# A change to a kernel

A Trainium2 kernel in Tile for eight cores. Each change is traced through the code before it is run; then its result is given, and at the end why.

## The inputs

From the reference program:

~~~python
kernel_name = 'mk_decoder_preln_d1_seqx_r4_385c3f'
~~~

The reference program's inputs, by name, type and shape, before any split over the cores:

~~~text
x: bfloat16 [8, 256, 512]
ctx_2048: bfloat16 [8, 256, 512]
L0_attn_Wq: bfloat16 [512, 512]
L0_attn_bq: bfloat16 [512]
L0_attn_Wk: bfloat16 [512, 512]
L0_attn_bk: bfloat16 [512]
L0_attn_Wv: bfloat16 [512, 512]
L0_attn_bv: bfloat16 [512]
L0_attn_Wo: bfloat16 [512, 512]
L0_attn_bo: bfloat16 [512]
L0_xattn_ssm_kernel: bfloat16 [32, 512]
L0_xattn_D: bfloat16 [32]
L0_ffn_w_router: bfloat16 [8, 512]
L0_ffn_w1: bfloat16 [8, 352, 512]
L0_ffn_w2: bfloat16 [8, 512, 352]
L0_ffn_w3: bfloat16 [8, 352, 512]
~~~

## The kernel

This version passes the check below.

~~~python
import math
import ml_dtypes
import numpy as np
import concourse.bass as bass
from concourse import mybir
from concourse.libnrt import ArmIdentity, PhysicalAddress, get_dma_mask_from_physical
BF = mybir.dt.bfloat16
F32 = mybir.dt.float32
ALU = mybir.AluOpType
ACT = mybir.ActivationFunctionType
AX = mybir.AxisListType
H, D, E = 16, 32, 512
NX, FE = 8, 352
CAP = 64
OFF = [0, 8, 15, 21, 26, 30, 33, 35, 36]
def input_shard_spec():
    batch = (("core_a", "core_b", "hbm"), None, None)
    return {"x": batch, "ctx_2048": batch}
def _slopes():
    start = 2 ** (-(2 ** -(math.log2(H) - 3)))
    return [start * start**i for i in range(H)]
def _aug_rows():
    bf = ml_dtypes.bfloat16
    a = np.zeros((128, 4, 2, 128), np.float32)
    sl = np.asarray(_slopes(), np.float32)
    for g in range(4):
        for c in range(4):
            a[32 * g + c, c] = 1.0
            a[32 * g + 4 + c, c] = 1.0
            rest = (sl[4 * c + g] * np.arange(256, dtype=np.float32)).reshape(2, 128)
            for r in range(3):
                term = rest.astype(bf).astype(np.float32)
                a[32 * g + 8 + r, c] = term
                rest = rest - term
    return a.astype(bf)
def kernel(tc, ins, outs):
    nc = tc.nc
    out = outs[0]
    slopes = _slopes()
    from contextlib import ExitStack
    with ExitStack() as es:
        cst = es.enter_context(tc.tile_pool(name="cst", bufs=1))
        wts = es.enter_context(tc.tile_pool(name="wts", bufs=1))
        big = es.enter_context(tc.tile_pool(name="big", bufs=1))
        wk = es.enter_context(tc.tile_pool(name="wk", bufs=2))
        sm = es.enter_context(tc.tile_pool(name="sm", bufs=4))
        dr = es.enter_context(tc.tile_pool(name="dr", bufs=1, space=bass.MemoryType.DRAM))
        pp = es.enter_context(tc.tile_pool(name="pp", bufs=7, space=bass.MemoryType.PSUM))
        es.enter_context(tc.manual_schedule())
        def ps(shape=(128, 512), dt=F32, tag="ps"):
            return pp.tile(list(shape), dt, tag=tag, name=tag, bufs={"ps": 6, "acc": 2}[tag])
        xin = big.tile([128, 2, E], BF, name="xin", tag="xin")
        nc.sync.dma_start(out=xin[:, 0, :], in_=ins["x"][0, 0:128, :])
        nc.scalar.dma_start(out=xin[:, 1, :], in_=ins["x"][0, 128:256, :])
        wqkvo = {}
        def load_w(n):
            w = wts.tile([128, 4, E], BF, name=n, tag=n)
            nc.sync.dma_start_transpose(out=w[:], in_=ins["L0_attn_" + n][:, :])
            wqkvo[n] = w
        kern = big.tile([32, 640], BF, name="kern")
        dcol = big.tile([32, 1], BF, name="dcol")
        brow = cst.tile([1, 2, E], BF, name="brow")
        bqk8 = cst.tile([8, 128], BF, name="bqk8")
        wrow = cst.tile([8, E], BF, name="wrow")
        aug_d = nc.inline_tensor(_aug_rows(), name="aug_rows")
        aug = cst.tile([128, 4, 2, 128], BF, name="aug")
        load_w("Wq")
        for i, n in enumerate(("bq", "bk")):
            nc.scalar.dma_start(out=bqk8[4 * i : 4 * i + 4, :], in_=ins["L0_attn_" + n][:].rearrange("(c p) -> c p", p=128))
        nc.scalar.dma_start(out=kern[:, 128:640], in_=ins["L0_xattn_ssm_kernel"][:, :])
        nc.scalar.dma_start(out=dcol[:], in_=ins["L0_xattn_D"][:].rearrange("(h o) -> h o", o=1))
        load_w("Wk")
        ctxT = big.tile([128, 4, 256], BF, name="ctxT")
        nc.sync.dma_start_transpose(out=ctxT[:], in_=ins["ctx_2048"][0])
        load_w("Wv")
        for i, n in enumerate(("bv", "bo")):
            nc.sync.dma_start(out=brow[0:1, i, :], in_=ins["L0_attn_" + n][:].rearrange("(o e) -> o e", o=1))
        nc.sync.dma_start(out=aug[:], in_=aug_d[:, :, :, :])
        nc.sync.dma_start(out=wrow[:], in_=ins["L0_ffn_w_router"][:, :])
        dist = cst.tile([128, 384], F32, name="dist")
        nc.gpsimd.iota(dist[:, 0:128], pattern=[[1, 128]], base=0, channel_multiplier=0,
                       allow_small_or_imprecise_dtypes=True)
        nc.gpsimd.iota(dist[:, 128:384], pattern=[[1, 256]], base=0, channel_multiplier=0,
                       allow_small_or_imprecise_dtypes=True)
        nc.gpsimd.affine_select(out=dist[:, 0:128], in_=dist[:, 0:128], pattern=[[-1, 128]], compare_op=ALU.is_ge,
                                fill=-1e30, base=0, channel_multiplier=1)
        nc.gpsimd.affine_select(out=dist[:, 128:384], in_=dist[:, 128:384], pattern=[[-1, 256]], compare_op=ALU.is_ge,
                                fill=-1e30, base=128, channel_multiplier=1)
        ident = cst.tile([128, 128], BF, name="ident")
        nc.gpsimd.memset(ident[:], 1.0)
        nc.gpsimd.affine_select(out=ident[:], in_=ident[:], pattern=[[-1, 128]], compare_op=ALU.is_equal,
                                fill=0.0, base=0, channel_multiplier=1)
        flip = cst.tile([128, 128], BF, name="flip")
        nc.gpsimd.memset(flip[:], 1.0)
        nc.gpsimd.affine_select(out=flip[:], in_=flip[:], pattern=[[1, 128]], compare_op=ALU.is_equal,
                                fill=0.0, base=-127, channel_multiplier=1)
        cmask = cst.tile([128, 1, 128], BF, name="cmask")
        nc.gpsimd.memset(cmask[:], 0.0)
        before = cst.tile([128, 128], BF, name="before")
        slots = cst.tile([128, NX, CAP], BF, name="slots")
        onec = cst.tile([128, 1], BF, name="onec")
        zeros = cst.tile([128, 512], BF, name="zeros")
        nc.vector.memset(zeros[:], 0.0)
        mhalf = cst.tile([128, 1], F32, name="mhalf")
        nc.vector.memset(mhalf[:], -0.5)
        ones = cst.tile([1, 128], BF, name="ones")
        nc.vector.memset(ones[:], 1.0)
        mm = big.tile([128, 2, 4, 32], BF, name="mm")
        nc.vector.memset(mm[:], 0.0)
        nc.vector.memset(mm[:, :, :, 8:11], 1.0)
        nc.vector.memset(kern[:, 0:128], 0.0)
        bias = big.tile([128, H, 384], F32, name="bias", tag="bias")
        def bias_rows(h0, h1):
            for h in range(h0, h1):
                nc.vector.tensor_scalar(bias[:, h, :], dist[:], float(slopes[h]), None, ALU.mult)
        def fill(n):
            p = ps(tag="acc")
            for _ in range(n):
                nc.tensor.matmul(p[:], lhsT=zeros[:, 0:128], rhs=zeros[:], start=True, stop=True)
        class LN:
            def __init__(self, src, name, dst=None):
                self.src = src
                self.st = sm.tile([128, 6], F32, name="st", tag="st")
                self.mv = sm.tile([128, 2], F32, name="mv", tag="mv")
                self.ve = sm.tile([128, 1], F32, name="ve", tag="ve")
                self.rs = sm.tile([128, 1], F32, name="rs", tag="rs")
                self.y = wk.tile([128, E], BF, name=name, tag="lnout", bufs=2)[:] if dst is None else dst
            def stats(self):
                nc.vector.bn_stats(self.st[:], self.src)
                nc.vector.bn_aggr(self.mv[:], self.st[:])
                nc.vector.tensor_scalar(self.ve[:], self.mv[:, 1:2], 1e-5, None, ALU.add)
                nc.gpsimd.tensor_tensor(self.rs[:], self.ve[:], mhalf[:], ALU.pow)
                return self
            def apply(self):
                nc.vector.tensor_scalar(self.y, self.src, self.mv[:, 0:1], self.rs[:], ALU.subtract, ALU.mult)
                return self
            def transposed(self, dst):
                p = ps((128, 4, 128), BF)
                for c in range(4):
                    nc.tensor.transpose(p[:, c, :], self.y[:, c * 128 : (c + 1) * 128], ident[:])
                nc.scalar.copy(dst, p[:])
        xnT = big.tile([128, 4, 256], BF, name="xnT", tag="xnT")
        bias_rows(0, 4)
        fill(9)
        l0 = LN(xin[:, 0, :], "xn")
        l1 = LN(xin[:, 1, :], "xn")
        l0.stats()
        l1.stats()
        l0.apply()
        l1.apply()
        nc.gpsimd.affine_select(out=cmask[:, 0, :], in_=cmask[:, 0, :], pattern=[[1, 128]], compare_op=ALU.is_ge,
                                fill=-1e30, base=0, channel_multiplier=-1)
        va = big.tile([128, 2, H, 33], BF, name="va")
        nc.gpsimd.memset(va[:, :, :, 32:33], 1.0)
        nc.gpsimd.memset(before[:], 1.0)
        nc.gpsimd.affine_select(out=before[:], in_=before[:], pattern=[[1, 128]], compare_op=ALU.is_gt,
                                fill=0.0, base=0, channel_multiplier=-1)
        nc.gpsimd.iota(slots[:], pattern=[[0, NX], [1, CAP]], base=-128, channel_multiplier=0,
                       allow_small_or_imprecise_dtypes=True)
        nc.gpsimd.memset(onec[:], 1.0)
        l0.transposed(xnT[:, :, 0:128])
        l1.transposed(xnT[:, :, 128:256])
        scale = 1.0 / math.sqrt(D)
        bqkT = cst.tile([128, 8], F32, name="bqkT")
        p = ps((128, 8), BF)
        nc.tensor.transpose(p[:], bqk8[:], ident[0:8, 0:8])
        nc.vector.tensor_scalar(bqkT[:, 0:4], p[:, 0:4], scale, None, ALU.mult)
        nc.vector.tensor_copy(bqkT[:, 4:8], p[:, 4:8])
        nc.vector.tensor_add(kern[:, 128:129], kern[:, 128:129], dcol[:])
        kscr = dr.tile([32, 640], BF, name="kscr")
        nc.sync.dma_start(out=kscr[:, :], in_=kern[:])
        xp = big.tile([128, 2, E], BF, name="xp")
        for t in range(2):
            nc.sync.dma_start(out=xp[:, t, :],
                              in_=ins["x"][0, t * 128 : (t + 1) * 128].rearrange("(h j) e -> j h e", j=8))
        load_w("Wo")
        toep = big.tile([128, 16, 576], BF, name="toep", tag="toep")
        for p0 in (0, 8):
            for a in range(2):
                src = kscr[2 * p0 + a : 2 * p0 + a + 1, 1:513]
                src = bass.AP(tensor=src.tensor, offset=src.offset, ap=[[1, 64], [1280, 8], [1, 576]])
                nc.sync.dma_start(out=toep[64 * a : 64 * a + 64, p0 : p0 + 8, :], in_=src)
        wq, wkk, wv, wo = (wqkvo[n] for n in ("Wq", "Wk", "Wv", "Wo"))
        w13, w2c, w2pad = {}, {}, []
        def load_w13(e0):
            if e0 == 6:
                v = big.tile([128, 2, 4, 2 * FE], BF, name="w13_6", tag="toep")[:]
            else:
                v = wts.tile([128, 2, 4, 2 * FE], BF, name=f"w13_{e0}")[:]
            for a, n in enumerate(("L0_ffn_w1", "L0_ffn_w3")):
                nc.sync.dma_start_transpose(out=v[:, a], in_=ins[n][e0 : e0 + 2].rearrange("e f h -> (e f) h"))
            for e in (e0, e0 + 1):
                w13[e] = [v[:, a, :, (e - e0) * FE : (e - e0 + 1) * FE] for a in range(2)]
        def load_w2(e0, n):
            v = wts.tile([128, 3, n, E], BF, name=f"w2_{e0}")[:]
            rows = ins["L0_ffn_w2"][e0 : e0 + n].rearrange("e h f -> (e h) f")
            flat = v.rearrange("p a e f -> p a (e f)")
            nc.sync.dma_start_transpose(out=flat[:, 0:2], in_=rows[:, 0:256])
            nc.sync.dma_start_transpose(out=flat[:, 2:3], in_=rows[:, 224:352])
            for e in range(e0, e0 + n):
                w2c[e] = v[:, :, e - e0, :]
        def zero_pad(e0, n):
            for e in range(e0, e0 + n):
                nc.gpsimd.memset(w2c[e][0:32, 2, :], 0.0)
        load_w13(0)
        load_w2(0, 4)
        load_w13(2)
        load_w13(4)
        load_w2(4, 2)
        bias_rows(4, 16)
        qT = big.tile([128, 4, 256], BF, name="qT")
        kT = big.tile([128, 4, 256], BF, name="kT")
        def project(w, c2):
            p = ps((128, 2, 256))
            for cc in range(2):
                c = 2 * c2 + cc
                for k in range(4):
                    nc.tensor.matmul(p[:, cc, :], lhsT=w[:, k, c * 128 : (c + 1) * 128], rhs=xnT[:, k, :],
                                     start=(k == 0), stop=(k == 3), skip_group_check=True)
            return p
        kT2 = big.tile([128, 8, 8, 16], BF, name="kT2", tag="kT2")
        kv = big.tile([128, 8, 36, 16], BF, name="kv")
        y = big.tile([128, 4, 36, 32], BF, name="y")
        def flips():
            src = ctxT[:].rearrange("p l (h a i) -> p l h a i", a=2, i=8)
            for half in range(2):
                p = ps((128, 4, 16, 8))
                for a in range(2):
                    nc.tensor.matmul(p[64 * a : 64 * a + 64], lhsT=flip[:, 64 - 64 * half : 128 - 64 * half],
                                     rhs=src[:, :, :, a, :], start=True, stop=True, skip_group_check=True)
                for l in range(4):
                    nc.scalar.copy(kT2[:, 2 * l + half].rearrange("p i h -> p h i"), p[:, l])
        for c2 in range(2):
            p = project(wq, c2)
            for cc in range(2):
                c = 2 * c2 + cc
                nc.scalar.activation(qT[:, c, :], p[:, cc, :], ACT.Identity, bias=bqkT[:, c : c + 1], scale=scale)
        for c2 in range(2):
            p = project(wkk, c2)
            nc.vector.tensor_tensor(kT[:, 2 * c2 : 2 * c2 + 2, :], p[:],
                                    bqkT[:, 4 + 2 * c2 : 6 + 2 * c2].rearrange("p (c o) -> p c o", o=1)
                                    .to_broadcast([128, 2, 256]), ALU.add)
            if c2 == 0:
                flips()
        mneg = big.tile([128, 2, 4, 4], F32, name="mneg")
        mT = big.tile([128, 256], BF, name="mT")
        PT = big.tile([128, 3, 4, 4, 128], BF, name="PT", tag="PT")
        x1 = big.tile([128, 2, E], F32, name="x1")
        rm = {}
        def rm_mm(t, c0, g0):
            nk = 128 * (t + 1)
            cs = 4 // (t + 1)
            tiles = {g: ps((128, cs, nk)) for g in (g0, g0 + 1)}
            for cc in range(cs):
                for g in tiles:
                    r = slice(32 * g, 32 * g + 32)
                    nc.tensor.matmul(tiles[g][:, cc, :], lhsT=qT[r, c0 + cc, t * 128 : t * 128 + 128],
                                     rhs=kT[r, c0 + cc, 0:nk], start=True, stop=True, skip_group_check=True)
            rm[t, c0, g0] = tiles
        def rm_dve(t, c0, g0):
            nk = 128 * (t + 1)
            cs = 4 // (t + 1)
            for g, tile_ in rm.pop((t, c0, g0)).items():
                for cc in range(cs):
                    c = c0 + cc
                    h = 4 * c + g
                    junk = wk.tile([128, 256], BF, name="junk")
                    nc.vector.tensor_tensor_reduce(
                        out=junk[:, 0:nk], in0=tile_[:, cc, :],
                        in1=bias[:, h, 0:128] if t == 0 else bias[:, h, 128:384],
                        scale=-1.0, scalar=3.0e38, op0=ALU.add, op1=ALU.min,
                        accum_out=mneg[:, t, g, c : c + 1])
        def max_split(t):
            nc.vector.tensor_copy(mm[:, t, :, 0:4], mneg[:, t])
            nc.vector.tensor_tensor(mm[:, t, :, 4:8], mneg[:, t], mm[:, t, :, 0:4], ALU.subtract)
        def max_rows(t):
            p = ps((128, 128), BF)
            nc.tensor.transpose(p[:], mm[:, t].rearrange("p g r -> p (g r)"), ident[:])
            nc.scalar.copy(mT[:, t * 128 : t * 128 + 128], p[:])
        sc = {}
        def scores(t, kt, g0):
            qs = slice(t * 128, t * 128 + 128)
            tiles = {g: ps((128, 4, 128)) for g in (g0, g0 + 1)}
            if kt == t:
                for g in tiles:
                    nc.tensor.matmul(tiles[g][:], lhsT=ident[:], rhs=cmask[:].to_broadcast([128, 4, 128]),
                                     start=True, stop=False, skip_group_check=True)
            for c in range(4):
                for g in tiles:
                    r = slice(32 * g, 32 * g + 32)
                    nc.tensor.matmul(tiles[g][:, c, :], lhsT=kT[r, c, kt * 128 : kt * 128 + 128],
                                     rhs=qT[r, c, qs], start=(kt != t and c == 0), stop=False, skip_group_check=True)
            sc[t, kt, g0] = tiles
        def expo(t, kt, g0):
            qs = slice(t * 128, t * 128 + 128)
            tiles = sc.pop((t, kt, g0))
            for c in range(4):
                for g in tiles:
                    r = slice(32 * g, 32 * g + 32)
                    nc.tensor.matmul(tiles[g][:, c, :], lhsT=aug[r, c, kt, :],
                                     rhs=mT[r, qs], start=False, stop=True, skip_group_check=True)
            for g in tiles:
                nc.scalar.activation(PT[:, t + kt, g], tiles[g][:], ACT.Exp)
        def v_proj(t):
            p = ps(tag="acc")
            nc.tensor.matmul(p[:], lhsT=ones[:], rhs=brow[0:1, 0, :], start=True, stop=False)
            for k in range(4):
                nc.tensor.matmul(p[:], lhsT=xnT[:, k, t * 128 : (t + 1) * 128], rhs=wv[:, k, :],
                                 start=False, stop=(k == 3))
            nc.scalar.copy(va[:, t, :, 0:32], p[:].rearrange("p (h d) -> p h d", d=32))
        pv, oo = {}, {}
        def pv_mm(t):
            for hb in range(2):
                p = pv[t, hb] = ps((128, 8, 33))
                for hh in range(8):
                    h = 8 * hb + hh
                    c, g = h // 4, h % 4
                    for kt in range(t + 1):
                        nc.tensor.matmul(p[:, hh, :], lhsT=PT[:, t + kt, g, c, :], rhs=va[:, kt, h, :],
                                         start=(kt == 0), stop=(kt == t), skip_group_check=True)
        def pv_norm(t):
            o = oo[t] = wk.tile([128, E], BF, name="o")
            for hb in range(2):
                p = pv.pop((t, hb))
                rc = sm.tile([128, 8, 1], F32, name="rc", tag="rc")
                nc.vector.reciprocal(rc[:], p[:, :, 32:33])
                nc.vector.tensor_tensor(o[:, hb * 256 : (hb + 1) * 256].rearrange("p (h d) -> p h d", d=32),
                                        p[:, :, 0:32], rc[:].to_broadcast([128, 8, 32]), ALU.mult)
        def attn_tr(t):
            o = oo.pop(t)
            pT = ps((128, 4, 128), BF)
            for c in range(4):
                nc.tensor.transpose(pT[:, c, :], o[:, c * 128 : (c + 1) * 128], ident[:])
            oT = oo[t] = wk.tile([128, 4, 128], BF, name="oT")
            nc.scalar.copy(oT[:].rearrange("p c (j h) -> p c h j", j=8), pT[:].rearrange("p c (h j) -> p c h j", j=8))
        wo_ps = {}
        def attn_wo(t):
            oT = oo.pop(t)
            p = wo_ps[t] = ps(tag="acc")
            nc.tensor.matmul(p[:], lhsT=ones[:], rhs=brow[0:1, 1, :], start=True, stop=False)
            for c in range(4):
                nc.tensor.matmul(p[:], lhsT=oT[:, c, :], rhs=wo[:, c, :], start=False, stop=(c == 3))
        def residual(t):
            nc.vector.tensor_tensor(x1[:, t, :], wo_ps.pop(t)[:], xp[:, t, :], ALU.add)
        def pairs(engine, i):
            n = 8 - i
            engine.tensor_tensor(kv[:, :, OFF[i] : OFF[i + 1], :], kT2[:, :, i:8, :],
                                 kT2[:, :, i : i + 1, :].to_broadcast([128, 8, n, 16]), ALU.mult)
        def conv(p0, n):
            tiles = [ps((128, 3, 4, 36)) for _ in range(2)]
            for hh in range(n):
                for d in range(-1, 7):
                    ob0 = (d + 1) // 2
                    for a in range(2):
                        r = slice(64 * a, 64 * a + 64)
                        nc.tensor.matmul(
                            tiles[a][:, hh, ob0:4, :],
                            lhsT=toep[r, p0 + hh, (d + 1) * 64 : (d + 1) * 64 + 128],
                            rhs=kv[r, 2 * ob0 - d : 7 - d : 2, :, p0 + hh],
                            start=(d == -1),
                            stop=(d == 6),
                            skip_group_check=True,
                        )
            for a in range(2):
                dst = y[:].rearrange("p l r (h a) -> p a h l r", a=2)[:, a, p0 : p0 + n]
                nc.scalar.copy(dst, tiles[a][:, 0:n])
        x2 = big.tile([128, 2, E], F32, name="x2")
        xn3T = big.tile([128, 4, 256], BF, name="xn3T", tag="xnT")
        cwB = big.tile([128, 2, NX, 128], BF, name="cwB", tag="kT2")
        wrt = cst.tile([128, 4, NX], BF, name="wrt")
        q2s, pacc = {}, {}
        def router_weights():
            p = ps((128, 4, NX), BF)
            for c in range(4):
                nc.tensor.transpose(p[:, c, :], wrow[:, c * 128 : (c + 1) * 128], ident[0:8, 0:8])
            nc.scalar.copy(wrt[:], p[:])
        def q_t(ln, t):
            q2 = q2s[t] = wk.tile([128, 4, 8, 16], BF, name="q2")
            ln.transposed(q2[:].rearrange("p l i h -> p l (i h)"))
        def gate_alloc(t):
            pacc[t] = ps(tag="acc")
        def gate(t, i):
            P, q2 = Pb[:, t], q2s[t]
            hs = slice(16 * t, 16 * t + 16)
            n = 8 - i
            nc.vector.tensor_tensor(P[:, :, i, i:8, :], y[:, :, OFF[i] : OFF[i + 1], hs],
                                    q2[:, :, i : i + 1, :].to_broadcast([128, 4, n, 16]), ALU.mult)
            if i < 7:
                nc.vector.tensor_tensor(P[:, :, i + 1 : 8, i, :], y[:, :, OFF[i] + 1 : OFF[i + 1], hs],
                                        q2[:, :, i + 1 : 8, :], ALU.mult)
        def gate_sum(t, r):
            for l in range(4):
                nc.tensor.matmul(pacc[t][:, l * 128 : (l + 1) * 128], lhsT=Pb[:, t, l, r].rearrange("p j h -> p (j h)"),
                                 rhs=ident[:], start=(r == 0 and l == 0), stop=(r == 7), skip_group_check=True)
        def gate_add(t):
            nc.vector.tensor_tensor(x2[:, t, :], pacc.pop(t)[:], x1[:, t, :], ALU.add)
        xn3 = big.tile([128, 2, E], BF, name="xn3")
        posm = big.tile([128, 2, NX, 1], BF, name="posm")
        cw = big.tile([128, 2, NX, 1], BF, name="cw")
        sel = big.tile([128, 2, NX], BF, name="sel")
        lg = big.tile([128, 2, NX], F32, name="lg")
        m8 = big.tile([128, 2, 8], F32, name="m8")
        count = big.tile([1, 1], F32, name="count")
        counti = big.tile([1, 1], mybir.dt.int32, name="counti")
        def choose(t):
            pl = ps((128, NX))
            for c in range(4):
                nc.tensor.matmul(pl[:], lhsT=xn3T[:, c, t * 128 : t * 128 + 128], rhs=wrt[:, c, :],
                                 start=(c == 0), stop=(c == 3))
            nc.vector.max(m8[:, t], pl[:])
            nc.vector.tensor_scalar(sel[:, t], pl[:], m8[:, t, 1:2], None, ALU.is_ge)
            nc.vector.tensor_copy(lg[:, t], pl[:])
        def rank(t):
            p = ps((128, NX))
            nc.tensor.matmul(p[:], lhsT=before[:], rhs=sel[:, t], start=True, stop=True)
            nc.vector.scalar_tensor_tensor(posm[:, t, :, 0], sel[:, t], -128.0, p[:], ALU.mult, ALU.add)
        def one_hot(t, base):
            d = wk.tile([128, NX, CAP], BF, name="d")
            key = posm[:, t]
            if base:
                key = sm.tile([128, NX, 1], BF, name="key", tag="key")
                nc.vector.tensor_scalar(key[:], posm[:, t], float(-base), None, ALU.add)
                key = key[:]
            nc.vector.tensor_tensor(d[:], slots[:], key.to_broadcast([128, NX, CAP]), ALU.is_equal)
            return d
        def mix(t):
            df = sm.tile([128, 1], F32, name="df", tag="df")
            nc.vector.tensor_tensor(df[:], m8[:, t, 0:1], m8[:, t, 1:2], ALU.subtract)
            th = sm.tile([128, 1], F32, name="th", tag="th")
            nc.scalar.activation(th[:], df[:], ACT.Tanh, scale=0.5)
            eq = sm.tile([128, NX], F32, name="eq", tag="eq")
            nc.vector.tensor_scalar(eq[:], lg[:, t], m8[:, t, 0:1], None, ALU.is_ge)
            wlo = sm.tile([128, 1], F32, name="wlo", tag="wlo")
            nc.vector.tensor_scalar(wlo[:], th[:], -0.5, 0.5, ALU.mult, ALU.add)
            mk = sm.tile([128, NX], F32, name="mk", tag="mk")
            nc.vector.tensor_scalar(mk[:], sel[:, t], wlo[:], None, ALU.mult)
            nc.vector.scalar_tensor_tensor(cw[:, t, :, 0], eq[:], th[:], mk[:], ALU.mult, ALU.add)
        def gather(t, d, tag):
            xg = wts.tile([128, 4, NX, CAP], BF, name="xg", tag=tag)
            for c in range(4):
                p = ps((128, NX, CAP))
                nc.tensor.matmul(p[:], lhsT=xn3[:, t, c * 128 : (c + 1) * 128], rhs=d[:], start=True, stop=True)
                (nc.vector.tensor_copy if c == 1 or c == 3 * t else nc.scalar.copy)(xg[:, c], p[:])
            return xg
        def back_dve(t, d):
            dw = wk.tile([128, NX, CAP], BF, name="dw", bufs=1)
            nc.vector.tensor_tensor(dw[:], d[:], cw[:, t].to_broadcast([128, NX, CAP]), ALU.mult)
            return dw
        def back_pe(dw):
            p = ps((128, 4, 128), BF)
            for q in range(4):
                nc.tensor.transpose(p[:, q, :], dw[:, 2 * q : 2 * q + 2, :].rearrange("p e s -> p (e s)"), ident[:])
            wt = wk.tile([128, 4, 128], BF, name="wt")
            nc.scalar.copy(wt[:], p[:])
            return wt
        fin = big.tile([128, 2, E], BF, name="fin", tag="xin")
        acc = {}
        def gates_mm(xg, q):
            hh = []
            for a in range(2):
                p = ps((128, 3, 2, CAP))
                for e in range(2):
                    for j, f0 in enumerate((0, 128, 224)):
                        for k in range(4):
                            nc.tensor.matmul(p[:, j, e, :], lhsT=w13[2 * q + e][a][:, k, f0 : f0 + 128],
                                             rhs=xg[:, k, 2 * q + e, :],
                                             start=(k == 0), stop=(k == 3), skip_group_check=True)
                hh.append(p)
            s = wk.tile([128, 3, 2, CAP], BF, name="s")
            nc.scalar.activation(s[:], hh[0][:], ACT.Silu)
            return s, hh[1]
        def gates_dve(sh):
            gw = wk.tile([128, 3, 2, CAP], BF, name="gw", bufs=4)
            nc.vector.tensor_tensor(gw[:], sh[0][:], sh[1][:], ALU.mult)
            return gw
        yb_of = []
        def down(t, q, gw):
            p = ps()
            for j in range(3):
                for e in range(2):
                    nc.tensor.matmul(p[CAP * e : CAP * e + CAP], lhsT=gw[:, j, e, :], rhs=w2c[2 * q + e][:, j, :],
                                     start=(j == 0), stop=(j == 2), skip_group_check=True)
            (nc.scalar.copy if q % 2 == 0 else nc.vector.tensor_copy)(yb_of[0][:, t, q, :], p[:])
        def combine(t, wt, first=True):
            if first:
                acc[t] = ps(tag="acc")
            for q in range(4):
                nc.tensor.matmul(acc[t][:], lhsT=wt[:, q, :], rhs=yb_of[0][:, t, q, :],
                                 start=(first and q == 0), stop=(q == 3), skip_group_check=True)
        def finish(t):
            nc.vector.tensor_tensor(fin[:, t, :], acc[t][:], x2[:, t, :], ALU.add)
        def max_count():
            p = ps((1, 2, NX))
            for t in range(2):
                nc.tensor.matmul(p[:, t, :], lhsT=onec[:], rhs=sel[:, t], start=True, stop=True, skip_group_check=True)
            nc.vector.reduce_max(count[:], p[:].rearrange("p t e -> p (t e)"), axis=AX.X)
            nc.vector.tensor_copy(counti[:], count[:])
        rm_mm(0, 0, 0)
        rm_mm(0, 0, 2)
        rm_dve(0, 0, 0)
        rm_dve(0, 0, 2)
        max_split(0)
        for i in range(2, 8):
            pairs(nc.gpsimd, i)
        v_proj(0)
        scores(0, 0, 0)
        rm_mm(1, 0, 0)
        max_rows(0)
        expo(0, 0, 0)
        scores(0, 0, 2)
        expo(0, 0, 2)
        rm_dve(1, 0, 0)
        pairs(nc.vector, 0)
        pairs(nc.vector, 1)
        rm_mm(1, 0, 2)
        rm_dve(1, 0, 2)
        fill(4)
        pv_mm(0)
        pv_norm(0)
        conv(0, 2)
        attn_tr(0)
        rm_mm(1, 2, 0)
        rm_dve(1, 2, 0)
        attn_wo(0)
        conv(2, 3)
        residual(0)
        a0 = LN(x1[:, 0, :], "qn").stats()
        rm_mm(1, 2, 2)
        conv(5, 3)
        a0.apply()
        rm_dve(1, 2, 2)
        max_split(1)
        q_t(a0, 0)
        v_proj(1)
        Pb = big.tile([128, 2, 4, 8, 8, 16], BF, name="P", tag="bias")
        scores(1, 1, 0)
        max_rows(1)
        expo(1, 1, 0)
        scores(1, 1, 2)
        expo(1, 1, 2)
        scores(1, 0, 0)
        expo(1, 0, 0)
        gate_alloc(0)
        for i in range(8):
            gate(0, i)
            gate_sum(0, i)
        gate_add(0)
        b0 = LN(x2[:, 0, :], "xn3", xn3[:, 0, :]).stats()
        scores(1, 0, 2)
        expo(1, 0, 2)
        pre = cst.tile([1, 1], BF, name="pre")
        nc.scalar.activation(pre[:], PT[0:1, 1, 3, 3, 127:128], ACT.Silu)
        b0.apply()
        pv_mm(1)
        yb_of.append(big.tile([128, 2, 4, E], BF, name="yb", tag="PT"))
        router_weights()
        b0.transposed(xn3T[:, :, 0:128])
        zero_pad(0, 4)
        pv_norm(1)
        conv(8, 3)
        attn_tr(1)
        choose(0)
        attn_wo(1)
        rank(0)
        residual(1)
        a1 = LN(x1[:, 1, :], "qn").stats()
        d0 = one_hot(0, 0)
        a1.apply()
        conv(11, 3)
        q_t(a1, 1)
        conv(14, 2)
        load_w13(6)
        load_w2(6, 2)
        xg0 = gather(0, d0, "Wq")
        gate_alloc(1)
        h00 = gates_mm(xg0, 0)
        for i in range(4):
            gate(1, i)
        g00 = gates_dve(h00)
        h01 = gates_mm(xg0, 1)
        for i in range(4, 8):
            gate(1, i)
        for r in range(8):
            gate_sum(1, r)
        gate_add(1)
        b1 = LN(x2[:, 1, :], "xn3", xn3[:, 1, :]).stats()
        b1.apply()
        g01 = gates_dve(h01)
        zero_pad(4, 2)
        down(0, 0, g00)
        down(0, 1, g01)
        b1.transposed(xn3T[:, :, 128:256])
        h02 = gates_mm(xg0, 2)
        choose(1)
        rank(1)
        d1 = one_hot(1, 0)
        g02 = gates_dve(h02)
        xg1 = gather(1, d1, "Wk")
        mix(0)
        dw0 = back_dve(0, d0)
        down(0, 2, g02)
        mix(1)
        h10 = gates_mm(xg1, 0)
        dw1 = back_dve(1, d1)
        wt0 = back_pe(dw0)
        g10 = gates_dve(h10)
        h11 = gates_mm(xg1, 1)
        down(1, 0, g10)
        wt1 = back_pe(dw1)
        max_count()
        g11 = gates_dve(h11)
        h12 = gates_mm(xg1, 2)
        zero_pad(6, 2)
        down(1, 1, g11)
        g12 = gates_dve(h12)
        h03 = gates_mm(xg0, 3)
        down(1, 2, g12)
        g03 = gates_dve(h03)
        h13 = gates_mm(xg1, 3)
        down(0, 3, g03)
        combine(0, wt0)
        g13 = gates_dve(h13)
        finish(0)
        most = nc.values_load(counti[0:1, 0:1], engines=(mybir.EngineType.PE, mybir.EngineType.DVE,
                                                         mybir.EngineType.Activation), min_val=0, max_val=128)
        down(1, 3, g13)
        combine(1, wt1)
        finish(1)
        with tc.If(most > CAP):
            for t in range(2):
                d = one_hot(t, CAP)
                xg = gather(t, d, "Wv")
                wt = back_pe(back_dve(t, d))
                for q in range(4):
                    down(t, q, gates_dve(gates_mm(xg, q)))
                combine(t, wt, first=False)
                finish(t)
        land = dr.tile([2, 8, 128, E], BF, name="land")
        phys = {ArmIdentity(k, n=128).logical: k for k in range(128)}
        dst_rows = [land[t].rearrange("b (h j) e -> b j h e", j=8) for t in range(2)]
        with tc.collective(replica_groups=[list(range(8))], shared_outs=[land[:]], sems=2) as cc:
            for arm in tc.SwitchCoreId([mybir.EngineType.Pool], n=128):
                me = arm.logical % 8
                root = phys[arm.logical - me]
                if me == 0:
                    cc.wait_entry_barrier(synchronizes=[land[:]])
                    counts = [bin(get_dma_mask_from_physical(phys[arm.logical + r], root)).count("1")
                              for r in range(1, 8)]
                    for t in range(2):
                        cc.wait_inc(cc.sems[t], sum(counts), acquire=[land[t]])
                        nc.gpsimd.dma_start(out=out[1:8, t * 128 : (t + 1) * 128].rearrange("b t e -> b (t e)"),
                                            in_=land[t, 1:8].rearrange("b p e -> b (p e)"))
                else:
                    pa = PhysicalAddress.from_phys(root, node_id=arm.node_id_4)
                    for t in range(2):
                        cc.remote_dma(dst_rows[t][me], fin[:, t, :], remote_sem=cc.sems[t], pid=pa.pnc,
                                      routing_id=pa.rid, dma_engine_mask=get_dma_mask_from_physical(int(arm), root))
        for t in range(2):
            nc.scalar.dma_start(out=out[0, t * 128 : (t + 1) * 128].rearrange("(h j) e -> j h e", j=8),
                                in_=fin[:, t, :])
~~~

## The check

Each version is built for the chip and then run in the instruction-level simulator with its race detector on. The run must end, and the outputs must be finite and agree with the reference within bounds. A version can fail by a data race, a semaphore race, a deadlock, NaN or inf, wrong values, a read of memory that it has not written, or a refusal by the build. The simulator fills memory that was never written with NaN and refuses most reads of bytes that still belong to an earlier tile. Tile gives a tile its slot at its first write; tiles of one tag take their slots in the order in which the code first writes them, while other ready work may be reordered; a deadlock over slots is found when the kernel is built.

## Change 1, to the kernel above

~~~diff
--- before.py
+++ after.py
@@ -158,6 +158,8 @@
         nc.gpsimd.iota(slots[:], pattern=[[0, NX], [1, CAP]], base=-128, channel_multiplier=0,
                        allow_small_or_imprecise_dtypes=True)
         nc.gpsimd.memset(onec[:], 1.0)
+        permute = cst.tile([128, 128], BF, name="permute")
+        nc.gpsimd.tensor_copy(permute[:].rearrange("p (j h) -> p j h", j=8), ident[:].rearrange("p (h j) -> p j h", j=8))
         l0.transposed(xnT[:, :, 0:128])
         l1.transposed(xnT[:, :, 128:256])
         scale = 1.0 / math.sqrt(D)
@@ -169,10 +171,6 @@
         nc.vector.tensor_add(kern[:, 128:129], kern[:, 128:129], dcol[:])
         kscr = dr.tile([32, 640], BF, name="kscr")
         nc.sync.dma_start(out=kscr[:, :], in_=kern[:])
-        xp = big.tile([128, 2, E], BF, name="xp")
-        for t in range(2):
-            nc.sync.dma_start(out=xp[:, t, :],
-                              in_=ins["x"][0, t * 128 : (t + 1) * 128].rearrange("(h j) e -> j h e", j=8))
         load_w("Wo")
         toep = big.tile([128, 16, 576], BF, name="toep", tag="toep")
         for p0 in (0, 8):
@@ -184,7 +182,7 @@
         w13, w2c, w2pad = {}, {}, []
         def load_w13(e0):
             if e0 == 6:
-                v = big.tile([128, 2, 4, 2 * FE], BF, name="w13_6", tag="toep")[:]
+                v = big.tile([128, 2, 4, 2 * FE], BF, name="w13_6")[:]
             else:
                 v = wts.tile([128, 2, 4, 2 * FE], BF, name=f"w13_{e0}")[:]
             for a, n in enumerate(("L0_ffn_w1", "L0_ffn_w3")):
@@ -245,7 +243,6 @@
         mneg = big.tile([128, 2, 4, 4], F32, name="mneg")
         mT = big.tile([128, 256], BF, name="mT")
         PT = big.tile([128, 3, 4, 4, 128], BF, name="PT", tag="PT")
-        x1 = big.tile([128, 2, E], F32, name="x1")
         rm = {}
         def rm_mm(t, c0, g0):
             nk = 128 * (t + 1)
@@ -302,7 +299,7 @@
             for g in tiles:
                 nc.scalar.activation(PT[:, t + kt, g], tiles[g][:], ACT.Exp)
         def v_proj(t):
-            p = ps(tag="acc")
+            p = ps(tag="acc" if t == 0 else "ps")
             nc.tensor.matmul(p[:], lhsT=ones[:], rhs=brow[0:1, 0, :], start=True, stop=False)
             for k in range(4):
                 nc.tensor.matmul(p[:], lhsT=xnT[:, k, t * 128 : (t + 1) * 128], rhs=wv[:, k, :],
@@ -333,15 +330,17 @@
                 nc.tensor.transpose(pT[:, c, :], o[:, c * 128 : (c + 1) * 128], ident[:])
             oT = oo[t] = wk.tile([128, 4, 128], BF, name="oT")
             nc.scalar.copy(oT[:].rearrange("p c (j h) -> p c h j", j=8), pT[:].rearrange("p c (h j) -> p c h j", j=8))
-        wo_ps = {}
+        acc = {}
+        def attn_pre(t):
+            acc[t] = ps(tag="acc")
+            nc.tensor.matmul(acc[t][:], lhsT=permute[:], rhs=xin[:, t, :], start=True, stop=False, skip_group_check=True)
+            nc.tensor.matmul(acc[t][:], lhsT=ones[:], rhs=brow[0:1, 1, :], start=False, stop=False,
+                             skip_group_check=True)
         def attn_wo(t):
             oT = oo.pop(t)
-            p = wo_ps[t] = ps(tag="acc")
-            nc.tensor.matmul(p[:], lhsT=ones[:], rhs=brow[0:1, 1, :], start=True, stop=False)
             for c in range(4):
-                nc.tensor.matmul(p[:], lhsT=oT[:, c, :], rhs=wo[:, c, :], start=False, stop=(c == 3))
-        def residual(t):
-            nc.vector.tensor_tensor(x1[:, t, :], wo_ps.pop(t)[:], xp[:, t, :], ALU.add)
+                nc.tensor.matmul(acc[t][:], lhsT=oT[:, c, :], rhs=wo[:, c, :], start=False, stop=(c == 3),
+                                 skip_group_check=True)
         def pairs(engine, i):
             n = 8 - i
             engine.tensor_tensor(kv[:, :, OFF[i] : OFF[i + 1], :], kT2[:, :, i:8, :],
@@ -364,11 +363,9 @@
             for a in range(2):
                 dst = y[:].rearrange("p l r (h a) -> p a h l r", a=2)[:, a, p0 : p0 + n]
                 nc.scalar.copy(dst, tiles[a][:, 0:n])
-        x2 = big.tile([128, 2, E], F32, name="x2")
         xn3T = big.tile([128, 4, 256], BF, name="xn3T", tag="xnT")
-        cwB = big.tile([128, 2, NX, 128], BF, name="cwB", tag="kT2")
         wrt = cst.tile([128, 4, NX], BF, name="wrt")
-        q2s, pacc = {}, {}
+        q2s = {}
         def router_weights():
             p = ps((128, 4, NX), BF)
             for c in range(4):
@@ -377,8 +374,6 @@
         def q_t(ln, t):
             q2 = q2s[t] = wk.tile([128, 4, 8, 16], BF, name="q2")
             ln.transposed(q2[:].rearrange("p l i h -> p l (i h)"))
-        def gate_alloc(t):
-            pacc[t] = ps(tag="acc")
         def gate(t, i):
             P, q2 = Pb[:, t], q2s[t]
             hs = slice(16 * t, 16 * t + 16)
@@ -390,10 +385,8 @@
                                         q2[:, :, i + 1 : 8, :], ALU.mult)
         def gate_sum(t, r):
             for l in range(4):
-                nc.tensor.matmul(pacc[t][:, l * 128 : (l + 1) * 128], lhsT=Pb[:, t, l, r].rearrange("p j h -> p (j h)"),
-                                 rhs=ident[:], start=(r == 0 and l == 0), stop=(r == 7), skip_group_check=True)
-        def gate_add(t):
-            nc.vector.tensor_tensor(x2[:, t, :], pacc.pop(t)[:], x1[:, t, :], ALU.add)
+                nc.tensor.matmul(acc[t][:, l * 128 : (l + 1) * 128], lhsT=Pb[:, t, l, r].rearrange("p j h -> p (j h)"),
+                                 rhs=ident[:], start=False, stop=(r == 7), skip_group_check=True)
         xn3 = big.tile([128, 2, E], BF, name="xn3")
         posm = big.tile([128, 2, NX, 1], BF, name="posm")
         cw = big.tile([128, 2, NX, 1], BF, name="cw")
@@ -454,47 +447,52 @@
             nc.scalar.copy(wt[:], p[:])
             return wt
         fin = big.tile([128, 2, E], BF, name="fin", tag="xin")
-        acc = {}
         def gates_mm(xg, q):
             hh = []
             for a in range(2):
-                p = ps((128, 3, 2, CAP))
-                for e in range(2):
-                    for j, f0 in enumerate((0, 128, 224)):
-                        for k in range(4):
-                            nc.tensor.matmul(p[:, j, e, :], lhsT=w13[2 * q + e][a][:, k, f0 : f0 + 128],
-                                             rhs=xg[:, k, 2 * q + e, :],
-                                             start=(k == 0), stop=(k == 3), skip_group_check=True)
+                p = ps((128, FE))
+                for k in range(4):
+                    for e in range(2):
+                        nc.tensor.matmul(p[CAP * e : CAP * e + CAP], lhsT=xg[:, k, 2 * q + e, :],
+                                         rhs=w13[2 * q + e][a][:, k, :],
+                                         start=(k == 0), stop=(k == 3), skip_group_check=True)
                 hh.append(p)
-            s = wk.tile([128, 3, 2, CAP], BF, name="s")
+            s = wk.tile([128, FE], BF, name="s")
             nc.scalar.activation(s[:], hh[0][:], ACT.Silu)
             return s, hh[1]
         def gates_dve(sh):
-            gw = wk.tile([128, 3, 2, CAP], BF, name="gw", bufs=4)
+            gw = wk.tile([128, FE], BF, name="gw")
             nc.vector.tensor_tensor(gw[:], sh[0][:], sh[1][:], ALU.mult)
             return gw
+        def hidden_t(gw):
+            p = ps((128, 3, 128), BF)
+            for j, f0 in enumerate((0, 128, 224)):
+                nc.tensor.transpose(p[:, j, :], gw[:, f0 : f0 + 128], ident[:])
+            gT = wk.tile([128, 3, 128], BF, name="gT", bufs=3)
+            nc.vector.tensor_copy(gT[:], p[:])
+            return gT
         yb_of = []
         def down(t, q, gw):
             p = ps()
             for j in range(3):
                 for e in range(2):
-                    nc.tensor.matmul(p[CAP * e : CAP * e + CAP], lhsT=gw[:, j, e, :], rhs=w2c[2 * q + e][:, j, :],
+                    nc.tensor.matmul(p[CAP * e : CAP * e + CAP], lhsT=gw[:, j, CAP * e : CAP * e + CAP], rhs=w2c[2 * q + e][:, j, :],
                                      start=(j == 0), stop=(j == 2), skip_group_check=True)
-            (nc.scalar.copy if q % 2 == 0 else nc.vector.tensor_copy)(yb_of[0][:, t, q, :], p[:])
-        def combine(t, wt, first=True):
-            if first:
-                acc[t] = ps(tag="acc")
+            nc.scalar.copy(yb_of[0][:, t, q, :], p[:])
+        def combine(t, wt):
             for q in range(4):
                 nc.tensor.matmul(acc[t][:], lhsT=wt[:, q, :], rhs=yb_of[0][:, t, q, :],
-                                 start=(first and q == 0), stop=(q == 3), skip_group_check=True)
+                                 start=False, stop=(q == 3), skip_group_check=True)
         def finish(t):
-            nc.vector.tensor_tensor(fin[:, t, :], acc[t][:], x2[:, t, :], ALU.add)
+            nc.vector.tensor_copy(fin[:, t, :], acc[t][:])
         def max_count():
             p = ps((1, 2, NX))
             for t in range(2):
                 nc.tensor.matmul(p[:, t, :], lhsT=onec[:], rhs=sel[:, t], start=True, stop=True, skip_group_check=True)
             nc.vector.reduce_max(count[:], p[:].rearrange("p t e -> p (t e)"), axis=AX.X)
             nc.vector.tensor_copy(counti[:], count[:])
+        load_w13(6)
+        load_w2(6, 2)
         rm_mm(0, 0, 0)
         rm_mm(0, 0, 2)
         rm_dve(0, 0, 0)
@@ -503,127 +501,118 @@
         for i in range(2, 8):
             pairs(nc.gpsimd, i)
         v_proj(0)
+        rm_mm(1, 0, 0)
+        rm_dve(1, 0, 0)
         scores(0, 0, 0)
-        rm_mm(1, 0, 0)
         max_rows(0)
         expo(0, 0, 0)
         scores(0, 0, 2)
         expo(0, 0, 2)
-        rm_dve(1, 0, 0)
+        rm_mm(1, 0, 2)
+        rm_dve(1, 0, 2)
+        attn_pre(0)
+        v_proj(1)
+        rm_mm(1, 2, 0)
+        rm_dve(1, 2, 0)
         pairs(nc.vector, 0)
         pairs(nc.vector, 1)
-        rm_mm(1, 0, 2)
-        rm_dve(1, 0, 2)
-        fill(4)
         pv_mm(0)
         pv_norm(0)
-        conv(0, 2)
+        rm_mm(1, 2, 2)
         attn_tr(0)
-        rm_mm(1, 2, 0)
-        rm_dve(1, 2, 0)
-        attn_wo(0)
-        conv(2, 3)
-        residual(0)
-        a0 = LN(x1[:, 0, :], "qn").stats()
-        rm_mm(1, 2, 2)
-        conv(5, 3)
-        a0.apply()
         rm_dve(1, 2, 2)
         max_split(1)
-        q_t(a0, 0)
-        v_proj(1)
         Pb = big.tile([128, 2, 4, 8, 8, 16], BF, name="P", tag="bias")
+        conv(0, 2)
+        attn_wo(0)
+        a0 = LN(acc[0][:], "qn").stats()
         scores(1, 1, 0)
         max_rows(1)
         expo(1, 1, 0)
         scores(1, 1, 2)
+        a0.apply()
         expo(1, 1, 2)
+        conv(2, 3)
         scores(1, 0, 0)
         expo(1, 0, 0)
-        gate_alloc(0)
-        for i in range(8):
+        q_t(a0, 0)
+        scores(1, 0, 2)
+        expo(1, 0, 2)
+        attn_pre(1)
+        conv(5, 3)
+        pv_mm(1)
+        yb_of.append(big.tile([128, 2, 4, E], BF, name="yb", tag="PT"))
+        pv_norm(1)
+        pre = cst.tile([1, 1], BF, name="pre")
+        nc.scalar.activation(pre[:], PT[0:1, 1, 3, 3, 127:128], ACT.Silu)
+        router_weights()
+        for i in range(4):
             gate(0, i)
             gate_sum(0, i)
-        gate_add(0)
-        b0 = LN(x2[:, 0, :], "xn3", xn3[:, 0, :]).stats()
-        scores(1, 0, 2)
-        expo(1, 0, 2)
-        pre = cst.tile([1, 1], BF, name="pre")
-        nc.scalar.activation(pre[:], PT[0:1, 1, 3, 3, 127:128], ACT.Silu)
+        attn_tr(1)
+        conv(8, 3)
+        for i in range(4, 8):
+            gate(0, i)
+            gate_sum(0, i)
+        b0 = LN(acc[0][:], "xn3", xn3[:, 0, :]).stats()
+        attn_wo(1)
+        a1 = LN(acc[1][:], "qn").stats()
         b0.apply()
-        pv_mm(1)
-        yb_of.append(big.tile([128, 2, 4, E], BF, name="yb", tag="PT"))
-        router_weights()
-        b0.transposed(xn3T[:, :, 0:128])
-        zero_pad(0, 4)
-        pv_norm(1)
-        conv(8, 3)
-        attn_tr(1)
-        choose(0)
-        attn_wo(1)
-        rank(0)
-        residual(1)
-        a1 = LN(x1[:, 1, :], "qn").stats()
-        d0 = one_hot(0, 0)
         a1.apply()
         conv(11, 3)
+        b0.transposed(xn3T[:, :, 0:128])
         q_t(a1, 1)
+        zero_pad(0, 4)
         conv(14, 2)
-        load_w13(6)
-        load_w2(6, 2)
-        xg0 = gather(0, d0, "Wq")
-        gate_alloc(1)
-        h00 = gates_mm(xg0, 0)
+        choose(0)
+        rank(0)
         for i in range(4):
             gate(1, i)
-        g00 = gates_dve(h00)
-        h01 = gates_mm(xg0, 1)
+            gate_sum(1, i)
+        d0 = one_hot(0, 0)
         for i in range(4, 8):
             gate(1, i)
-        for r in range(8):
-            gate_sum(1, r)
-        gate_add(1)
-        b1 = LN(x2[:, 1, :], "xn3", xn3[:, 1, :]).stats()
+            gate_sum(1, i)
+        xg0 = gather(0, d0, "Wq")
+        b1 = LN(acc[1][:], "xn3", xn3[:, 1, :]).stats()
+        h00 = gates_mm(xg0, 0)
         b1.apply()
-        g01 = gates_dve(h01)
-        zero_pad(4, 2)
-        down(0, 0, g00)
-        down(0, 1, g01)
         b1.transposed(xn3T[:, :, 128:256])
-        h02 = gates_mm(xg0, 2)
+        g00 = gates_dve(h00)
+        zero_pad(4, 4)
+        h01 = gates_mm(xg0, 1)
         choose(1)
         rank(1)
         d1 = one_hot(1, 0)
-        g02 = gates_dve(h02)
+        g00 = hidden_t(g00)
+        down(0, 0, g00)
+        g01 = gates_dve(h01)
         xg1 = gather(1, d1, "Wk")
         mix(0)
+        mix(1)
         dw0 = back_dve(0, d0)
-        down(0, 2, g02)
-        mix(1)
-        h10 = gates_mm(xg1, 0)
         dw1 = back_dve(1, d1)
-        wt0 = back_pe(dw0)
-        g10 = gates_dve(h10)
-        h11 = gates_mm(xg1, 1)
-        down(1, 0, g10)
-        wt1 = back_pe(dw1)
         max_count()
-        g11 = gates_dve(h11)
-        h12 = gates_mm(xg1, 2)
-        zero_pad(6, 2)
-        down(1, 1, g11)
-        g12 = gates_dve(h12)
-        h03 = gates_mm(xg0, 3)
-        down(1, 2, g12)
-        g03 = gates_dve(h03)
-        h13 = gates_mm(xg1, 3)
-        down(0, 3, g03)
-        combine(0, wt0)
-        g13 = gates_dve(h13)
-        finish(0)
-        most = nc.values_load(counti[0:1, 0:1], engines=(mybir.EngineType.PE, mybir.EngineType.DVE,
-                                                         mybir.EngineType.Activation), min_val=0, max_val=128)
-        down(1, 3, g13)
+        units = [(0, 1), (1, 0), (1, 1), (0, 2), (1, 2), (0, 3), (1, 3)]
+        xgs = (xg0, xg1)
+        hs = {(0, 1): g01}
+        wt0 = wt1 = None
+        for n, u in enumerate(units):
+            if n + 1 < len(units):
+                nxt = gates_mm(xgs[units[n + 1][0]], units[n + 1][1])
+            g = hidden_t(hs.pop(u))
+            if n + 1 < len(units):
+                hs[units[n + 1]] = gates_dve(nxt)
+            if n == 2:
+                wt0 = back_pe(dw0)
+            if n == 3:
+                wt1 = back_pe(dw1)
+            down(*u, g)
+            if u == (0, 3):
+                combine(0, wt0)
+                finish(0)
+                most = nc.values_load(counti[0:1, 0:1], engines=(mybir.EngineType.PE, mybir.EngineType.DVE,
+                                                                 mybir.EngineType.Activation), min_val=0, max_val=128)
         combine(1, wt1)
         finish(1)
         with tc.If(most > CAP):
@@ -632,8 +621,8 @@
                 xg = gather(t, d, "Wv")
                 wt = back_pe(back_dve(t, d))
                 for q in range(4):
-                    down(t, q, gates_dve(gates_mm(xg, q)))
-                combine(t, wt, first=False)
+                    down(t, q, hidden_t(gates_dve(gates_mm(xg, q))))
+                combine(t, wt)
                 finish(t)
         land = dr.tile([2, 8, 128, E], BF, name="land")
         phys = {ArmIdentity(k, n=128).logical: k for k in range(128)}
~~~

### Trace

1. The hunks, in order.
- `permute` [128,128] BF is added in `cst`, filled by a GpSimd copy of `ident`.
- `xp` and its two DMAs go.
- `w13_6` leaves the `toep` tag and takes its own space in `big`.
- `x1`, `x2`, `cwB`, `residual`, `gate_alloc` and `gate_add` go.
- `v_proj(1)` uses tag `ps`.
- `attn_pre` opens `acc[t]`; `attn_wo`, `gate_sum` and `combine` add into it with `start=False`.
- LN reads `acc[t][:]` from PSUM.
- `gates_mm` swaps its operands into [128,352]; `hidden_t` and tag `gT` (bufs=3) are new; `gw` drops to 2 bufs.
- `down` always evacuates on ScalarE.
- `finish` becomes a copy.
- The main sequence is reordered, ending in a `units` loop.

2. Is `permute` right? Its column j*16+h copies `ident` column h*8+j, so the matmul puts row h*8+j of `xin` at partition j*16+h. The removed `xp` load, "(h j) e -> j h e", gave that order. GpSimd writes `ident` earlier, and the copy stays in its own partitions. The values are bf16, so a 0/1 matmul passes them exactly. Closed.

3. Does `acc[t]` keep its sum? `attn_pre` writes all 512 columns on 128 partitions with `start=True`, setting every bit of the bank. Then come bo, four Wo matmuls, 8*4 `gate_sum` matmuls and four `combine` matmuls, all with `start=False`. No later start lands in that bank. `stop` has no effect on the hardware, by the Trainium skill's PSUM page. That page also allows a synchronised read in the middle of a group, and Tile orders the LN reads against the PE writes. Slots of tag `acc`: `fill` takes one and `v_proj(0)` the other; `acc[0]` and `acc[1]` follow after those are released. `v_proj(1)` no longer asks for one. Two slots are enough.

4. Are the gate rows complete? Row r of `Pb` gets columns below r from earlier gates and the rest from gate r, so `gate_sum(t, r)` after `gate(t, r)` reads only written bytes. Token block 0 needs heads 0 to 7: conv(0,2), (2,3) and (5,3) precede it. Block 1 needs (8,3), (11,3) and (14,2), which also precede it. `q2s[1]` precedes `gate(1,0)`.

5. Feed-forward shapes. `p[64e:64e+64]` is [64,352] fp32, 1408 bytes in a bank. The starts for e=0 and e=1 clear different quadrant pairs, so interleaving them is harmless. `hidden_t` makes [128,3,128]; columns 64e to 64e+63 are expert e, matching `down`. For j=2 the doubled rows 224 to 255 meet zeros: `zero_pad(0,4)` and `zero_pad(4,4)` precede the uses, and the loads now precede both.

6. Shared slots. `yb` takes the PT slot at its first write, in `down(0,0)`; `pre` reads PT before that in the code. `Pb` is first written after `rm_dve(1,2,2)`, the last bias read. `fin` is first written after both reads of `xin` in `attn_pre`. All close.

7. Does SBUF hold it? Bytes per partition, padded to 32:
- cst 10688.
- wts 16384 + 33792 + 24576 = 74752.
- big: 5920 (xin, kern, dcol, ctxT, mm) + 24576 (bias) + 2048 (xnT) + 2112 (va) + 18432 (toep) + 6144 (qT, kT, kT2) + 18432 (kv, y) + 12928 (mneg, mT, PT) + 2048 (xn3) + 288 + 11264 (w13_6) = 104192.
- wk 19456: six pairs of 1024, junk 1024, dw 1024, s 1408, gw 1408, gT 2304.
- sm 11*4*32 = 1408.

The sum is 210496 against about 212,800. It fits.

8. PSUM tag `ps`, six slots. At the worst place in code order, `rm_mm(0, 0, 0)` and `rm_mm(0, 0, 2)` before the first `rm_dve`, four `rm_mm` tiles live together. Each release is by a reader that can run. Closed.

9. Tag `dw`: `back_dve` makes it with `bufs=1`. The new lines are `dw0 = back_dve(0, d0)`, `dw1 = back_dve(1, d1)`, `max_count()`, then the loop, where `wt0 = back_pe(dw0)` waits for `n == 2`. Can `dw1` be written? It needs the slot of `dw0`, which is released only by the four PE transposes in `back_pe(dw0)`.

10. What stands on PE before those transposes? Trip n=0: gates of (1,0), `hidden_t(g01)` transposes, `down(0,1)`. Trip n=1: gates of (1,1), a transpose, `down(1,0)`. Trip n=2: gates of (0,2), a transpose, then `back_pe(dw0)`. `down(0,1)` reads `gT`, which `nc.vector.tensor_copy(gT[:], p[:])` writes. On VectorE that copy is coded after the `dw1` multiply. The chain is: `dw1` multiply waits on `back_pe(dw0)`, which is behind `down(0,1)` on PE, which waits on the gT copy, which is behind the `dw1` multiply on VectorE.

11. Did the old order have this cycle? There `dw1` also preceded `back_pe(dw0)`, but PE had only `gates_mm(xg1, 0)` and work before it to finish, and no VectorE instruction coded after `dw1` fed it. So the old order closed and the new one does not.

12. Could reordering free it? If the copy of `gT` may pass the blocked multiply on VectorE, PE reaches `back_pe(dw0)` and the slot frees. The kernel enters `tc.manual_schedule()`, and its sequence is hand-interleaved, which points to each engine keeping code order. How far that mode forbids overtaking is not printed, so this remains the doubt.

13. Weighing: arithmetic, PSUM bits, space and shared slots hold. The riskiest data access, the open `acc[t]` sum, is closed by its single `start=True`. The one fault is the `dw` slot cycle, certain wherever VectorE keeps code order. The forecast is a deadlock found when the kernel is built.

Verdict before the run: it deadlocks (chance of passing: 36 in 100).

### Result

The version deadlocked.

~~~text
concourse.bass_interp.DeadlockException: Deadlock detected!
Tile dw_1305 (needed by I-1306, InstTensorTensor from kernel.py::440) is waiting for a slot of tag 'dw' (without tag= or offset=, a tile's tag is its name) of pool 'wk' (bufs=1); all of that tag's slots are held by dw_1303.
If the tiles on a line above must be live at the same time, raise bufs= for their tag or give some of them another tag.
Core 0, ins I-1310, InstTensorReduce from kernel.py::492 deadlocked waiting for instruction I-1306, InstTensorTensor from kernel.py::440 to start in instruction I-1310
Core 0, ins I-1311, InstTensorCopy from kernel.py::493 deadlocked waiting for instruction I-1310, InstTensorReduce from kernel.py::492 to complete in instruction I-1311
Core 0, ins I-1337, InstTensorCopy from kernel.py::472 deadlocked waiting for instruction I-1311, InstTensorCopy from kernel.py::493 to start in instruction I-1337
Core 0, ins I-1339, InstTensorTensor from kernel.py::465 deadlocked waiting for instruction I-1337, InstTensorCopy from kernel.py::472 to start in instruction I-1339
Core 0, ins I-1341, InstMatmult from kernel.py::479 deadlocked waiting for instruction I-1337, InstTensorCopy from kernel.py::472 to complete in instruction I-1341
Core 0, ins I-1342, InstMatmult from kernel.py::479 deadlocked waiting for instruction I-1337, InstTensorCopy from kernel.py::472 to complete in instruction I-1342
Core 0, ins I-1342, InstMatmult from kernel.py::479 deadlocked waiting for instruction I-1341, InstMatmult from kernel.py::479 to start in instruction I-1342
Core 0, ins I-1343, InstMatmult from kernel.py::479 deadlocked waiting for instruction I-1342, InstMatmult from kernel.py::479 to start in instruction I-1343
Core 0, ins I-1343, InstMatmult from kernel.py::479 deadlocked waiting for 
~~~

## Trying a fix

Steps 9 and 10 found this. `dw_1305` is `dw1`, `dw_1303` is `dw0`; I-1306 is the blocked multiply. I-1337, line 472, is the `gT` copy, for which `down`'s matmul I-1341, line 479, waits. Creating `dw1` after `back_pe(dw0)` frees the slot first.

~~~diff
--- before.py
+++ after.py
@@ -592,5 +592,4 @@
         mix(1)
         dw0 = back_dve(0, d0)
-        dw1 = back_dve(1, d1)
         max_count()
         units = [(0, 1), (1, 0), (1, 1), (0, 2), (1, 2), (0, 3), (1, 3)]
@@ -606,4 +605,5 @@
             if n == 2:
                 wt0 = back_pe(dw0)
+                dw1 = back_dve(1, d1)
             if n == 3:
                 wt1 = back_pe(dw1)
~~~

The slot of `dw0` is now released by transposes coded before the multiply that writes `dw1`, and `back_pe(dw1)` follows at n=3. No bytes are added. `d1` lives longer, but its tag has two slots and asks for no third before the conditional. A count of the other tags in code order finds no shortage. The remaining risk is a hidden fault in the values or in the long-open `acc` sums. Chance of passing: 85 in 100.

The patched version passed the check.

The run confirms that `dw1`, written after `back_pe(dw0)`, builds and gives values within bounds in the simulator; the patched version was not run on a chip. The patch cures the fault and keeps the rest of the change. It gives up the early place of the `dw1` multiply, which now waits for trip `n == 2`. Dropping `bufs=1` in `back_dve` is another place to mend, at 1024 bytes per partition.

## Why change 1 failed

By the check's rule, a tile gets its slot at its first write. With `bufs=1`, everything that the reader of `dw0` waits for must be able to finish without work held behind the next writer of `dw`.

The original had the same single slot and also coded `dw1` before `wt0 = back_pe(dw0)`. What protected it was that no PE work in front of those transposes needed VectorE work coded after the `dw1` multiply.

On a chip. The build stops while the instructions are being ordered, so no program exists and nothing reaches a chip.

The trace in hindsight. The forecast of a deadlock was right. Steps 9 and 10 decided it, and both hold. The total of step 7 recounts to 210496 bytes, and the try adds none; a second `dw` slot would make it 211520 of about 212,800. Step 4 is wrong to say that block 0 needs heads 0 to 7: `hs` takes entries 0 to 15 of the last axis of `y`, and the three `conv` calls that it names cover the pair indices 0 to 7 that fill them. Its conclusion about the order holds.

Step 12 left open whether the `gT` copy could pass the blocked multiply, because the rules of `tc.manual_schedule()` are not printed. The result settles that here: the copy stays behind the two `max_count()` instructions, and they stay behind the multiply. The patched version passed, which supports the closings of steps 2 to 8 for the check's inputs.

To carry over. When a consumer that frees a one-slot tile is moved later under `manual_schedule`, or new work is put in front of it, list what now precedes it on its engine, and check that none of it needs, directly or through other engines, work that is held behind the next writer of that tag.
